# Expert output stage: the combine sums regrouped into 256-column pieces, with their y_rows buffer, PSUM banks, loads, stores and last-unit ending reworked

A Trainium2 kernel in raw Bass, reviewed for correctness before it was run.

## The reference

~~~python
import numpy as np
import jax
import jax.numpy as jnp
def _softmax(x, axis=-1):
    return jax.nn.softmax(x, axis=axis)
def _gelu(x):
    return jax.nn.gelu(x, approximate=True)
def _silu(x):
    return jax.nn.silu(x)
def _sigmoid(x):
    return jax.nn.sigmoid(x)
def _layernorm(x, axis=-1, eps=1e-05):
    m = jnp.mean(x, axis=axis, keepdims=True)
    v = jnp.var(x, axis=axis, keepdims=True)
    return (x - m) / jnp.sqrt(v + eps)
def _scatter_add(tgt, idx, src, axis=0):
    return tgt.at[idx].add(src)
def _segment_sum(src, seg, n):
    return jax.ops.segment_sum(src, seg, n)
kernel_name = 'mk_xattn_ffn_d1_seqx_r2_0ffeea'
def setup_inputs(seed: int=0):
    np.random.seed(seed)
    _w = jnp.asarray
    def _rec_inputs():
        import jax
        import jax.numpy as jnp
        _rk = jax.random.key(seed)
        x = -0.0002928 + 1 * jax.random.normal(jax.random.fold_in(_rk, 1), (4, 1024, 512), jnp.float32)
        _lenS = 1024 - jax.random.randint(jax.random.fold_in(_rk, 7), (4,), 0, max(1, 1024 // 4) + 1, jnp.int32)
        _lenS2 = 1024 - jax.random.randint(jax.random.fold_in(_rk, 8), (4,), 0, max(1, 1024 // 4) + 1, jnp.int32)
        _ctx_1024P = jax.random.normal(jax.random.fold_in(_rk, 11), (4, 16, 512), jnp.float32)
        _ctx_1024c = jax.random.dirichlet(jax.random.fold_in(_rk, 511), 0.3 * jnp.ones((16,), jnp.float32), (4, 1024))
        _ctx_1024t = jnp.einsum('bsk,bkd->bsd', _ctx_1024c, _ctx_1024P)
        _ctx_1024t = _ctx_1024t * jax.lax.rsqrt(jnp.mean(jnp.square(_ctx_1024t)) + 1e-12) * 0.953939
        ctx_1024 = -1.39393e-06 + 0.999914 * (_ctx_1024t + 0.3 * jax.random.normal(jax.random.fold_in(_rk, 611), (4, 1024, 512), jnp.float32))
        return (x, ctx_1024)
    x, ctx_1024 = _rec_inputs()
    def _L0_xattn_setup():
        import jax, jax.numpy as jnp
        import numpy as np
        EMBED_PHI = 512
        EMBED_F = 512
        HIDDEN_F = 512
        N_HEADS = 16
        B, S = (2, 1024)
        key = jax.random.key(seed)
        ks = jax.random.split(key, 9)
        sphi = 1.0 / np.sqrt(EMBED_PHI)
        sf = 1.0 / np.sqrt(EMBED_F)
        sh = 1.0 / np.sqrt(HIDDEN_F)
        return {'q': jax.random.normal(ks[0], (B, S, EMBED_PHI), jnp.float32), 'k': jax.random.normal(ks[1], (B, S, EMBED_PHI), jnp.float32), 'v': jax.random.normal(ks[2], (B, S, EMBED_F), jnp.float32), 'Wq': jax.random.normal(ks[3], (HIDDEN_F, EMBED_PHI), jnp.float32) * sphi, 'Wk': jax.random.normal(ks[4], (HIDDEN_F, EMBED_PHI), jnp.float32) * sphi, 'Wv': jax.random.normal(ks[5], (HIDDEN_F, EMBED_F), jnp.float32) * sf, 'bv': jax.random.normal(ks[6], (HIDDEN_F,), jnp.float32) * sf, 'Wo': jax.random.normal(ks[7], (EMBED_F, HIDDEN_F), jnp.float32) * sh, 'bo': jax.random.normal(ks[8], (EMBED_F,), jnp.float32) * sh}
    _L0_xattn_all = _L0_xattn_setup()
    _L0_xattn_in = {k: v for k, v in _L0_xattn_all.items() if k in ('Wq', 'Wk', 'Wv', 'bv', 'Wo', 'bo')}
    del _L0_xattn_all
    def _L0_ffn_setup():
        import jax, jax.numpy as jnp
        import numpy as np
        DM = 512
        NEXPERTS = 32
        EXPERTSETS = 4
        EXPERTSIZE = 32
        BATCH, SEQ = (4, 1024)
        key = jax.random.key(seed)
        k0, k1, k2, k3 = jax.random.split(key, 4)
        scale = 0.02
        x = jax.random.normal(k0, (BATCH, SEQ, DM), jnp.float32)
        controller = jax.random.normal(k1, (DM, NEXPERTS, EXPERTSETS), jnp.float32) * scale
        f1 = jax.random.normal(k2, (DM, NEXPERTS, EXPERTSETS, EXPERTSIZE), jnp.float32) * scale
        bias = jnp.zeros((NEXPERTS, EXPERTSETS, EXPERTSIZE), jnp.float32)
        f2 = jax.random.normal(k3, (NEXPERTS, EXPERTSETS, EXPERTSIZE, DM), jnp.float32) * scale
        return {'x': x, 'controller': controller, 'f1': f1, 'bias': bias, 'f2': f2}
    _L0_ffn_all = _L0_ffn_setup()
    _L0_ffn_in = {k: v for k, v in _L0_ffn_all.items() if k in ('controller', 'f1', 'bias', 'f2')}
    del _L0_ffn_all
    return {'x': x, 'ctx_1024': ctx_1024, 'L0_xattn_Wq': _L0_xattn_in['Wq'], 'L0_xattn_Wk': _L0_xattn_in['Wk'], 'L0_xattn_Wv': _L0_xattn_in['Wv'], 'L0_xattn_bv': _L0_xattn_in['bv'], 'L0_xattn_Wo': _L0_xattn_in['Wo'], 'L0_xattn_bo': _L0_xattn_in['bo'], 'L0_ffn_controller': _L0_ffn_in['controller'], 'L0_ffn_f1': _L0_ffn_in['f1'], 'L0_ffn_bias': _L0_ffn_in['bias'], 'L0_ffn_f2': _L0_ffn_in['f2']}
def reference(x, ctx_1024, L0_xattn_Wq, L0_xattn_Wk, L0_xattn_Wv, L0_xattn_bv, L0_xattn_Wo, L0_xattn_bo, L0_ffn_controller, L0_ffn_f1, L0_ffn_bias, L0_ffn_f2):
    import jax
    import jax.numpy as jnp
    def _L0_xattn_ref(q, k, v, Wq, Wk, Wv, bv, Wo, bo):
        import jax, jax.numpy as jnp
        import numpy as np
        EMBED_PHI = 512
        EMBED_F = 512
        HIDDEN_F = 512
        N_HEADS = 16
        B, S = (2, 1024)
        Bq, Sq, _ = q.shape
        hd = HIDDEN_F // N_HEADS
        scale = 1.0 / np.sqrt(hd)
        qh = (q @ Wq.T).reshape(Bq, Sq, N_HEADS, hd).transpose(0, 2, 1, 3)
        kh = (k @ Wk.T).reshape(Bq, Sq, N_HEADS, hd).transpose(0, 2, 1, 3)
        vh = (v @ Wv.T + bv).reshape(Bq, Sq, N_HEADS, hd).transpose(0, 2, 1, 3)
        scores = jnp.einsum('bhsd,bhtd->bhst', qh, kh) * scale
        mask = jnp.triu(jnp.ones((Sq, Sq), dtype=bool), k=0).at[0, 0].set(False)
        scores = jnp.where(mask, -jnp.inf, scores)
        probs = jax.nn.softmax(scores, axis=-1)
        out = jnp.einsum('bhst,bhtd->bhsd', probs, vh)
        out = out.transpose(0, 2, 1, 3).reshape(Bq, Sq, HIDDEN_F)
        return out @ Wo.T + bo
    def _L0_ffn_ref(x, controller, f1, bias, f2):
        import jax, jax.numpy as jnp
        import numpy as np
        DM = 512
        NEXPERTS = 32
        EXPERTSETS = 4
        EXPERTSIZE = 32
        BATCH, SEQ = (4, 1024)
        B, L, d = x.shape
        t = controller.shape[1]
        g = L // t
        grouped = x.reshape(B, g, t, d)
        logits = jnp.einsum('bgtd,des->bgtes', grouped, controller)
        tie = jnp.linspace(0.0, 1e-06, t, dtype=logits.dtype).reshape(t, 1, 1)
        logits = logits + tie
        perm = (logits == jnp.max(logits, axis=-3, keepdims=True)).astype(x.dtype)
        perm = jax.lax.stop_gradient(perm)
        dispatched = jnp.einsum('bgtd,bgtes->bgesd', grouped, perm)
        inner = jax.nn.relu(jnp.einsum('bgesd,desf->bgesf', dispatched, f1) + bias)
        intermediate = jnp.einsum('bgesf,esfd->bgesd', inner, f2)
        out = jnp.einsum('bgesd,bgtes->bgtd', intermediate, perm)
        return out.reshape(B, L, d)
    x = x + _L0_xattn_ref(_layernorm(x, axis=-1), ctx_1024, ctx_1024, L0_xattn_Wq, L0_xattn_Wk, L0_xattn_Wv, L0_xattn_bv, L0_xattn_Wo, L0_xattn_bo)
    x = x + _L0_ffn_ref(_layernorm(x, axis=-1), L0_ffn_controller, L0_ffn_f1, L0_ffn_bias, L0_ffn_f2)
    return x
_drawn_inputs = setup_inputs
def setup_inputs(seed=0):
    import zlib
    import numpy as np
    out = dict(_drawn_inputs(seed))
    spreads = {'L0_ffn_bias': (0.0, 0.588)}
    factors = {}
    for name, (base, spread) in spreads.items():
        noise = np.random.default_rng([zlib.crc32(name.encode()), seed]).standard_normal(out[name].shape)
        drawn = base * np.exp(spread * noise) if base else spread * noise
        out[name] = jnp.asarray(drawn.astype(out[name].dtype))
    for name, factor in factors.items():
        out[name] = (out[name] * factor).astype(out[name].dtype)
    return out
~~~

## The kernel before

This version passed the check below.

Parts that the change does not touch are left out, as marked.

~~~python
from contextlib import ExitStack
import concourse.bass as bass
from concourse import mybir
F32 = mybir.dt.float32
F32R = mybir.dt.float32r
BF16 = mybir.dt.bfloat16
ALU = mybir.AluOpType
ACT = mybir.ActivationFunctionType
AX = mybir.AxisListType
P = 128
B, S, D = 4, 1024, 512
H, HD = 16, 32
HG = 4
NG = H // HG
T = B * S
CH = 512
NCH = T // CH
KD = D // P
TT = CH // P
E, ES = 32, 4
NE = E * ES
F = 32
GT = E
NGR = T // GT
E4 = NE // 4
EPS = 1e-5
SCALE = float(HD) ** -0.5
MASKED = -1e30
SLOTS = 3
class Plan:
    pass
def scratch(nc):
    m = Plan()
    m.q_hi = nc.dram_tensor("q_hi", (NG, P, T), F32).ap()
    m.q_lo = nc.dram_tensor("q_lo", (NG, P, T), F32).ap()
    m.k_hi = nc.dram_tensor("k_hi", (NG, P, T), F32).ap()
    m.k_lo = nc.dram_tensor("k_lo", (NG, P, T), F32).ap()
    m.mean_rstd = nc.dram_tensor("mean_rstd_rows", (NCH, TT, 2, P), F32).ap()
    m.v = nc.dram_tensor("v_rows", (T, D), F32).ap()
    m.o = nc.dram_tensor("o_t", (NG, P, T), F32).ap()
    m.pick = nc.dram_tensor("pick_rows", (T // P, NE, P), F32).ap()
    m.x2 = nc.dram_tensor("x_mid", (T, D), F32).ap()
    m.xn = nc.dram_tensor("x_mid_norm", (T, D), F32).ap()
# ... lines 44 to 46 left out
def router_of(nc, ctx, a, m, keep, homes):
    NT = T // P
    GQ = P // GT
    CHAIN = 7
    XR = 3
    MID, END = 2, 3
    F1_PARTS = 4
    def sem(name):
        return ctx.enter_context(nc.semaphore(name))
    def put(name, shape, dt, offset):
        return nc.alloc_sbuf_tensor_at(name, shape, dt, offset=offset)
    TILE = KD * D * 4
    ROWS = XR * D * 4
# ... lines 60 to 86 left out
    A, TB, LB, DB = 0, 2, 4, 6
# ... lines 88 to 128 left out
    def sync(sp):
        def load_o(i):
            if i == NT * 3 // 4:
                for stored in homes.o_stored:
                    sp.wait_ge(stored, homes.o_count)
            if i >= 2 * XR:
                sp.wait_ge(o_lo_done, i - 2 * XR + 1)
# ... lines 136 to 138 left out
        def load_x(i):
            if i >= XR:
                sp.wait_ge(x2_done, i - XR + 1)
            sp.dma_start(xb[:, i % XR], x_src[i]).then_inc(x_loaded[i % XR], 16)
        def second_quarter(h):
            n = NT // 2
            for u in range(XR):
                sp.wait_ge(xn_stored[u], 16 * len(range(u, (h + 1) * n, XR)))
            if h == 1:
                sp.wait_ge(keep.raw_in, 16)
            sp.dma_start(keep.raw[1][:, h * n * P:(h + 1) * n * P].rearrange("p (i d) -> p i d", d=P),
                         m.xn.rearrange("(i p) (k d) -> k p i d", p=P, d=P)[1, :, h * n:(h + 1) * n]).then_inc(keep.raw_in, 16)
        for s in range(NT + END):
            if s + XR < NT:
                load_o(s + XR)
            if 0 < s <= NT:
                sp.wait_ge(x2_done, s)
                sp.dma_start(x2_dst[s - 1], x2[:, (s - 1) % XR]).then_inc(x2_stored[(s - 1) % XR], 16)
                if s - 1 + XR < NT:
                    load_x(s - 1 + XR)
            if s >= END:
                sp.wait_ge(pick_t_done, s - END + 1)
                sp.dma_start(m.pick[s - END], pick_t[:, (s - END) % XR]).then_inc(pick_stored[(s - END) % XR], 16)
            if 0 < s <= NT:
                sp.wait_ge(xn_done, s)
# ... lines 164 to 166 left out
            if s % 3 == 2 and s // 3 < 2 * F1_PARTS:
                k, part = divmod(s // 3, F1_PARTS)
                cols = slice(part * NE * F // F1_PARTS, (part + 1) * NE * F // F1_PARTS)
                sp.dma_start(keep.f1[:, k, cols], f1_src[k, :, cols]).then_inc(f1_early, 16)
            if s == NT * 3 // 4:
                second_quarter(0)
# ... lines 173 to 186 left out
    def scalar_weights(act):
        act.wait_ge(const_in, 16 * 5)
        act.copy(wo_hi[:], wo_raw[:]).then_inc(wo_split, 1)
    def scalar_tiles(act):
        for i in range(XR):
            act.wait_ge(o_loaded[i], 16)
            act.copy(o_hi[:, i], o_raw[:, i]).then_inc(o_hi_done, 1)
    def scalar(act):
        def o_part(i):
            act.wait_ge(o_loaded[i % XR], (i // XR) * 16 + 16)
            if i >= XR:
                act.wait_ge(attended, i - XR + 1)
            act.copy(o_hi[:, i % XR], o_raw[:, i % XR]).then_inc(o_hi_done, 1)
        for s in range(NT + END):
            mid, end = s - MID, s - END
# ... lines 202 to 204 left out
            if 0 <= mid < NT:
                act.wait_ge(turned, mid + 1)
                if mid >= 2:
                    act.wait_ge(routed, mid - 1)
                act.copy(xn_t[:, mid % 2], bank[:, TB + mid % 2]).then_inc(xn_t_done, 1)
            if 0 < s <= NT:
                act.wait_ge(xn_done, s)
                act.copy(keep.x0[:, s - 1], xn[:, (s - 1) % XR, 0:P]).then_inc(x0_done, 1)
            if XR <= s + 2 < NT:
                o_part(s + 2)
            if 0 <= end:
                act.wait_ge(pick_turned, end + 1)
                act.copy(keep.pick_tok[:, end], bank[:, DB + end % 2, 0:NE]).then_inc(pick_kept, 1)
    def vector_weights(dve):
        dve.wait_ge(const_in, 16 * 5)
# ... lines 220 to 225 left out
    def vector(dve):
        def link(i, n, ins):
            ins.then_inc(chain, 1)
            dve.wait_ge(chain, i * CHAIN + n)
        grouped = "p (g t) -> p g t"
        def add_tie(i):
            dve.wait_ge(routed, i + 1)
            if i > 0:
                dve.wait_ge(pick_t_done, i)
            dve.tensor_tensor(bank[:, LB + i % 2, 0:P].rearrange(grouped, g=GQ),
                              bank[:, LB + i % 2, 0:P].rearrange(grouped, g=GQ),
# ... lines 237 to 242 left out
        def choose(i):
# ... lines 244 to 247 left out
            dve.tensor_tensor(pick_t[:, i % XR].rearrange(grouped, g=GQ),
                              bank[:, LB + i % 2, 0:P].rearrange(grouped, g=GQ),
                              best[:].unsqueeze(2).broadcast_to([P, GQ, GT]),
                              ALU.is_equal).then_inc(pick_t_done, 1)
        def add_input(i):
            dve.wait_ge(attended, i + 1)
# ... lines 254 to 256 left out
            dve.tensor_tensor(x2[:, i % XR], bank[:, A + i % 2], xb[:, i % XR],
                              ALU.add).then_inc(x2_done, 1)
        def spread(i):
            dve.wait_ge(x2_done, i + 1)
            dve.bn_stats(stats[:], x2[:, i % XR]).then_inc(chain, 1)
        def moments(i):
            dve.wait_ge(chain, i * CHAIN + 1)
# ... lines 264 to 268 left out
        def apply(i):
# ... lines 270 to 273 left out
            if i >= XR:
                dve.wait_ge(xn_stored[i % XR], (i // XR) * 16)
                dve.wait_ge(turned, i - XR + 1)
                dve.wait_ge(x0_done, i - XR + 1)
            dve.tensor_scalar(xn[:, i % XR], x2[:, i % XR], mv[:, 0:1], rstd[:], ALU.subtract,
                              ALU.mult).then_inc(xn_done, 1)
# ... lines 280 to 296 left out
    def tensor(pe, taken, all_taken):
# ... lines 298 to 306 left out
        for s in range(NT + END):
            mid, end = s - MID, s - END
            if s < NT:
# ... lines 310 to 313 left out
                if s >= 2:
                    pe.wait_ge(x2_done, s - 1)
                project_out(s, range(0, KD // 2))
            if 0 <= mid < NT:
                pe.wait_ge(xn_done, mid + 1)
                if mid >= 2:
                    pe.wait_ge(xn_t_done, mid - 1)
                for k in range(KD):
                    mm = pe.transpose(bank[:, TB + mid % 2, k * P:(k + 1) * P], xn[:, mid % XR, k * P:(k + 1) * P],
                                      ident[:])
                mm.then_inc(turned, 1)
            if s < NT:
                project_out(s, range(KD // 2, KD)).then_inc(attended, 1)
            if 0 <= end:
                if end == 0:
                    pe.wait_ge(taken, all_taken)
                pe.wait_ge(pick_t_done, end + 1)
                if end >= 2:
                    pe.wait_ge(pick_kept, end - 1)
                pe.transpose(bank[:, DB + end % 2, 0:P], pick_t[:, end % XR], ident[:]).then_inc(pick_turned, 1)
            if 0 <= mid < NT:
                pe.wait_ge(xn_t_done, mid + 1)
                if mid >= 2:
                    pe.wait_ge(pick_t_done, mid - 1)
                for k in range(KD):
                    mm = pe.matmul(bank[:, LB + mid % 2, 0:P], ctl[:, k], xn_t[:, mid % 2, k],
                                   start=(k == 0), stop=(k == KD - 1))
                mm.then_inc(routed, 1)
    router = Plan()
    router.sync_weights, router.sync_tiles, router.sync = sync_weights, sync_tiles, sync
# ... lines 344 to 352 left out
def experts_of(nc, ctx, a, m, kept, router, bank):
    NT = T // P
    GQ = P // GT
    TS = 4
    SETS = NT // TS
    EQ = 4
    NQ = E4 // EQ
    UT = 4
    XR, SR = 3, 4
    HALVES = 2
    DH = D // HALVES
    UNITS = B * HALVES
    CHUNKS = DH // P
    IDX = NE // 4
    MQ = IDX // 4
    PAIRS = MQ
    RING = 3
    ONCE = 32
    SUM = 2 * RING
    LAST = 2
    SUMS = [(h * CHUNKS + ch, b * 2 + w) for h in range(HALVES) for b in range(B) for ch in range(CHUNKS) for w in range(2)]
    def sem(name):
        return ctx.enter_context(nc.semaphore(name))
    inner, pick_tok, x0, f1, bias = kept.inner, kept.pick_tok, kept.x0, kept.f1, kept.bias
    raw, raw_in = kept.raw, kept.raw_in
    wide, x2, o_sum = kept.wide, kept.x2_in, kept.o_sum
    disp = wide[:].rearrange("p (e g) -> p e g", e=NE)
    y = [wide[:, i * IDX * DH:(i + 1) * IDX * DH].rearrange("p (d i) -> p d i", i=IDX) for i in range(2)]
    y_rows = [nc.alloc_sbuf_tensor_at(f"y_rows{i}", [P, GT // 2, P, 2], F32, offset=at)
              for i, at in enumerate((kept.at["raw1"], kept.at["f1"] + NE * F * 4))]
    pick = nc.alloc_sbuf_tensor_at("pick_exp", [P, T // P, NE], F32, offset=kept.at["pick"])
    f2 = [t.rearrange("p (e d) -> p e d", d=D)
          for t in (kept.spare[:], x0[:].rearrange("p i d -> p (i d)"), raw[0][:], f1[:, 0])]
    PIECE = E4 // len(f2)
    gathered = sem("gathered")
    taken_a = sem("taken_a")
    taken_v = sem("taken_v")
    hidden = sem("hidden")
    inner_done = sem("inner_done")
    paced = [sem("paced0"), sem("paced1")]
    f2_late = [sem(f"f2_late{i}") for i in range(len(f2))]
    PIECES = (("rows2", 4), ("f2_0", 2), ("f1_2", 4), ("f2_1", 2), ("rows3", 4), ("f1_3", 4), ("f2_2", 2), ("f2_3", 2), ("pick", 4))
    FIRST_PIECE = {name: sum(n for _, n in PIECES[:i]) for i, (name, _) in enumerate(PIECES)}
    COUNT = dict(PIECES)
# ... lines 397 to 402 left out
    stored = [sem(f"out_stored{i}") for i in range(SR)]
    active = sem("inner_active")
    made = sem("y_made")
    kept_y = sem("y_kept")
    turned = sem("y_turned")
    last_turned = sem("y_last_turned")
    summed = sem("summed")
    sum_kept = sem("sum_kept")
    added = sem("added")
    added_last = sem("added_last")
    xn_src = m.xn.rearrange("(i p) (k d) -> k p i d", p=P, d=P)
    f1_src = a.f1.rearrange("(k p) (e f) -> k p (e f)", p=P, f=F)
    x2_src = m.x2.rearrange("(u n p) (c d) -> c u p n d", n=UT, p=P, d=P)
    o_dst = a.out.rearrange("b s d -> (b s) d").rearrange("(u n p) (c d) -> c u p n d", n=UT, p=P, d=P)
    p_src = m.pick.rearrange("i e t -> e i t")
    f2_src = a.f2.rearrange("p (i e) d -> i p e d", e=PIECE)
    def sync(sp):
        def issue(name, part, to, of):
            n = FIRST_PIECE[name] + part
            if n >= 2:
                sp.wait_ge(paced[n % 2], 16 * (n // 2))
            sp.dma_start(to, of).then_inc(paced[n % 2], 16)
        def load_rows(k):
            sp.wait_ge(gathered, (k - 1) * SETS)
            for q in range(4):
                issue(f"rows{k}", q, raw[k % 2][:, q * T // 4:(q + 1) * T // 4].rearrange("p (i d) -> p i d", d=P),
# ... lines 429 to 439 left out
            elif i == 3:
                sp.wait_ge(hidden, (KD - 1) * NQ)
            for q in range(2):
                es = slice(q * PIECE // 2, (q + 1) * PIECE // 2)
                issue(f"f2_{i}", q, f2[i][:, es, 0:DH], f2_src[i][:, es, 0:DH])
        def load_late(i):
            for q in range(2):
                es = slice(q * PIECE // 2, (q + 1) * PIECE // 2)
                sp.dma_start(f2[i][:, es, DH:D], f2_src[i][:, es, DH:D]).then_inc(f2_late[i], 16)
        def load_x(v):
            if v >= XR:
                sp.wait_ge(added, v - XR + 1)
            sp.dma_start(x2[:, v % XR], x2_src[SUMS[v][0], SUMS[v][1]]).then_inc(x_in[v % XR], 16)
        def store(v):
            if v < len(SUMS) - LAST:
                sp.wait_ge(added, v + 1)
            else:
                sp.wait_ge(added_last, v - len(SUMS) + LAST + 1)
            sp.dma_start(o_dst[SUMS[v][0], SUMS[v][1]], o_sum[:, v % SR]).then_inc(stored[v % SR], 16)
        sp.wait_ge(raw_in, 32)
        sp.wait_ge(router.x2_done, NT)
        sp.wait_ge(router.pick_t_done, NT)
        sp.wait_ge(router.pick_kept, NT)
        load_rows(2)
        for u, stored_x2 in enumerate(router.x2_stored):
            sp.wait_ge(stored_x2, 16 * len(range(u, NT, len(router.x2_stored))))
        for v in range(XR):
            load_x(v)
        load_f2(0)
        load_f1(2)
        load_f2(1)
# ... lines 471 to 475 left out
        for u, stored_pick in enumerate(router.pick_stored):
            sp.wait_ge(stored_pick, 16 * len(range(u, NT, len(router.pick_stored))))
        for h in range(4):
            issue("pick", h, pick[:, h * (NT // 4):(h + 1) * (NT // 4)], p_src[:, h * (NT // 4):(h + 1) * (NT // 4)])
# ... lines 480 to 485 left out
        for i in range(SR):
            sp.wait_ge(stored[i], 16 * (len(SUMS) // SR))
    def gpsimd(pool):
        for v in range(len(SUMS) - LAST):
            pool.wait_ge(x_in[v % XR], 16 * (v // XR + 1))
            pool.wait_ge(sum_kept, v + 1)
            pool.tensor_tensor(o_sum[:, v % SR], o_sum[:, v % SR], x2[:, v % XR], ALU.add).then_inc(added, 1)
    def gathered_rows(n, half):
        groups = slice(half * GQ // 2, (half + 1) * GQ // 2)
        return (disp[:, :, n * TS * GQ:(n + 1) * TS * GQ].rearrange("p e (t g) -> p e t g", g=GQ)[:, :, :, groups],
                bank[:, n % 2 * GQ:(n % 2 + 1) * GQ].rearrange("p g (t e) -> p e t g", t=TS)[:, :, :, groups])
    def tiles_left(eng):
        for stored_tiles in (router.x2_stored, router.xn_stored, router.pick_stored):
            for u, left in enumerate(stored_tiles):
                eng.wait_ge(left, 16 * len(range(u, NT, len(stored_tiles))))
    def scalar(act):
        def activate(n):
            act.wait_ge(inner_done, (KD - 1) * NQ + n + 1)
            part = inner[:, n * EQ:(n + 1) * EQ]
            act.activation(part, part, ACT.Relu).then_inc(active, 1)
        def keep(u, pair):
            n, mp, qp = u * PAIRS + pair, pair // 2, pair % 2
            act.wait_ge(made, n + 1)
            if pair == 0 and u >= 2:
                act.wait_ge(turned, (u - 1) * CHUNKS)
            to = y[u % 2][:, :, pair * 4:pair * 4 + 4].rearrange("p d (m q) -> p d m q", q=2)
            act.copy(to, bank[:, n % RING * 2:n % RING * 2 + 2].rearrange("p q (m d) -> p d m q", m=2)).then_inc(kept_y, 1)
        def keep_sum(v):
            act.wait_ge(summed, v + 1)
            if v >= SR:
                act.wait_ge(stored[v % SR], 16 * (v // SR))
            act.copy(o_sum[:, v % SR].rearrange("p n d -> p (n d)"), bank[:, SUM + v % 2]).then_inc(sum_kept, 1)
        tiles_left(act)
        act.wait_ge(router.pick_t_done, NT)
        act.wait_ge(router.xn_done, NT)
        for k in range(KD):
            for n in range(SETS):
                act.wait_ge(gathered, k * SETS + n + 1)
                if k > 0 and n == 0:
                    act.wait_ge(hidden, k * NQ)
                act.copy(*gathered_rows(n, 0)).then_inc(taken_a, 1)
        for n in range(NQ):
            activate(n)
        for pair in range(PAIRS):
            keep(0, pair)
        for u in range(UNITS):
            for pair in range(PAIRS):
                if u + 1 < UNITS:
                    keep(u + 1, pair)
                if pair < 2 and u > 0:
                    keep_sum(u * 2 * CHUNKS - 2 + pair)
                elif 4 <= pair < 6 and u != UNITS - 2:
                    keep_sum(u * 2 * CHUNKS + pair - 4)
            if u == UNITS - 2:
                for w in range(2):
                    keep_sum(u * 2 * CHUNKS + w)
    def vector(dve):
        def add_up(k, n):
            part = inner[:, n * EQ:(n + 1) * EQ]
            got = bank[:, n].rearrange("p (e g) -> p e g", e=EQ)
            dve.wait_ge(hidden, k * NQ + n + 1)
            if k == 0:
                dve.tensor_tensor(part, got, bias[:, n * EQ:(n + 1) * EQ].unsqueeze(2).broadcast_to([P, EQ, NGR]),
                                  ALU.add).then_inc(inner_done, 1)
            else:
                dve.wait_ge(inner_done, (k - 1) * NQ + n + 1)
                dve.tensor_tensor(part, got, part, ALU.add).then_inc(inner_done, 1)
        def turn(u, ch):
            dve.wait_ge(kept_y, (u + 1) * PAIRS)
            if u > 0:
                dve.wait_ge(summed, ((u - 1) * CHUNKS + ch) * 2 + 2)
            for d in range(0, P, ONCE):
                ins = dve.transpose(y_rows[ch][:, :, d:d + ONCE].rearrange("p a d b -> p d a b"),
                                    y[u % 2][:, ch * P + d:ch * P + d + ONCE])
                if u == UNITS - 1 and (d + ONCE) % (P // 2) == 0:
                    ins.then_inc(last_turned, 1)
            if u < UNITS - 1:
                ins.then_inc(turned, 1)
        tiles_left(dve)
        dve.wait_ge(router.x0_done, NT)
        dve.wait_ge(router.f1_early, router.f1_count)
        for k in range(KD):
            for n in range(SETS):
                dve.wait_ge(gathered, k * SETS + n + 1)
                if k > 0 and n == 0:
                    dve.wait_ge(hidden, k * NQ)
                dve.tensor_copy(*gathered_rows(n, 1)).then_inc(taken_v, 1)
            for n in range(NQ):
                add_up(k, n)
        for u in range(UNITS):
            for ch in range(CHUNKS):
                turn(u, ch)
        for v in range(len(SUMS) - LAST, len(SUMS)):
            dve.wait_ge(x_in[v % XR], 16 * (v // XR + 1))
            dve.wait_ge(stored[v % SR], 16 * (v // SR))
            dve.wait_ge(summed, v + 1)
            dve.tensor_tensor(o_sum[:, v % SR].rearrange("p n d -> p (n d)"), bank[:, SUM + v % 2],
                              x2[:, v % XR].rearrange("p n d -> p (n d)"), ALU.add).then_inc(added_last, 1)
    def tensor(pe):
        def gather(k, n):
            if k == 1:
                pe.wait_ge(raw_in, n // (SETS // 2) * 16 + 16)
            elif k > 1 and n % 2 == 0:
                landed(pe, f"rows{k}", n // 2 + 1)
            if n >= 2:
                pe.wait_ge(taken_a, k * SETS + n - 1)
                pe.wait_ge(taken_v, k * SETS + n - 1)
            elif k > 0:
                pe.wait_ge(inner_done, (k - 1) * NQ + (n + 1) * GQ)
            for t in range(TS):
                i = n * TS + t
                rows = x0[:, i] if k == 0 else raw[k % 2][:, i * P:(i + 1) * P]
                for g in range(GQ):
                    part = slice(g * GT, (g + 1) * GT)
                    mm = pe.matmul(bank[:, n % 2 * GQ + g, t * NE:(t + 1) * NE], rows[part], pick_tok[part, i],
                                   start=True, stop=True, tile_position=(g * GT, 0))
            mm.then_inc(gathered, 1)
        def layer_one(k):
            if k == 0:
# ... lines 605 to 609 left out
            for n in range(NQ):
                for e in range(EQ):
                    for q in range(4):
                        es = e * IDX + n // 2 * 8 + q // 2 * 4 + n % 2 * 2 + q % 2
                        mm = pe.matmul(bank[q * F:(q + 1) * F, n, e * NGR:(e + 1) * NGR],
                                       f1[:, k % 2, es * F:(es + 1) * F], disp[:, es], start=True, stop=True,
                                       tile_position=(0, q * F), skip_group_check=True)
                mm.then_inc(hidden, 1)
        def make(u, pair):
            b, h, mp, qp = u % B, u // B, pair // 2, pair % 2
            n = u * PAIRS + pair
# ... lines 621 to 626 left out
            if n >= RING:
                pe.wait_ge(kept_y, n - RING + 1)
            else:
                pe.wait_ge(inner_done, (KD - 1) * NQ + n * 2 + 2)
            for i in range(2):
                for q in range(qp * 2, qp * 2 + 2):
                    part = slice(q * F, (q + 1) * F)
                    for c in range(4):
                        e = (mp * 2 + i) * 4 + c
                        mm = pe.matmul(bank[c * GT:(c + 1) * GT, n % RING * 2 + q % 2, i * DH:(i + 1) * DH],
                                       inner[part, e, b * GT:(b + 1) * GT], f2[e // PIECE][part, e % PIECE, h * DH:(h + 1) * DH],
                                       start=True, stop=True, tile_position=(q * F, c * GT), skip_group_check=True)
            mm.then_inc(made, 1)
        def combine(u, ch):
            for w in range(2):
                v = (u * CHUNKS + ch) * 2 + w
                if v == 0:
                    landed(pe, "pick")
                    pe.wait_ge(inner_done, KD * NQ)
                if w == 0:
                    pe.wait_ge(turned, u * CHUNKS + ch + 1)
                if v >= 2:
                    pe.wait_ge(sum_kept, v - 1)
                for n in range(UT):
                    i = SUMS[v][1] * UT + n
                    for g in range(GQ):
                        mm = pe.matmul(bank[g * GT:(g + 1) * GT, SUM + v % 2, n * P:(n + 1) * P],
                                       pick[:, i, g * GT:(g + 1) * GT], y_rows[ch][:, ((w * UT + n) * GQ + g) // 2, :, g % 2],
                                       start=True, stop=True, tile_position=(0, g * GT))
                mm.then_inc(summed, 1)
        pe.wait_ge(router.pick_kept, NT)
        pe.wait_ge(router.x0_done, NT)
        pe.wait_ge(router.x2_done, NT)
        pe.wait_ge(router.xn_t_done, NT)
        pe.wait_ge(router.pick_t_done, NT)
        def combine_last(ch):
            for part in range(2):
                pe.wait_ge(last_turned, ch * 2 + part + 1)
                cols = slice(part * P // 2, (part + 1) * P // 2)
                for w in range(2):
                    v = ((UNITS - 1) * CHUNKS + ch) * 2 + w
                    pe.wait_ge(sum_kept, v - 1)
                    for n in range(UT):
                        i = SUMS[v][1] * UT + n
                        for g in range(GQ):
                            mm = pe.matmul(bank[g * GT:(g + 1) * GT, SUM + v % 2, n * P + part * P // 2:n * P + (part + 1) * P // 2],
                                           pick[:, i, g * GT:(g + 1) * GT], y_rows[ch][:, ((w * UT + n) * GQ + g) // 2, cols, g % 2],
                                           start=True, stop=True, tile_position=(0, g * GT))
                    if part == 1:
                        mm.then_inc(summed, 1)
        for k in range(KD):
            for n in range(SETS):
                gather(k, n)
            layer_one(k)
        for pair in range(PAIRS):
            make(0, pair)
        for u in range(UNITS):
            for pair in range(PAIRS):
                if u + 1 < UNITS:
                    make(u + 1, pair)
                if pair == 1 and u > 0:
                    combine(u - 1, 1)
                if u < UNITS - 2 and pair == 4:
                    combine(u, 0)
            if u == UNITS - 2:
                combine(u, 0)
            elif u == UNITS - 1:
                combine_last(0)
        combine_last(1)
    experts = Plan()
    experts.sync, experts.gpsimd, experts.scalar = sync, gpsimd, scalar
    experts.vector, experts.tensor = vector, tensor
    return experts
def project_attend_route(nc, a, m, keep):
    NIT = B * NG
    ST = S // P
    R = 3 * HD
    NB = CH // 32
    LOADS = 10 * 16
    STEPS = [(0, 0), (0, 3), (0, 1), (0, 2)] + [(1, j) for j in (4, 0, 5, 1, 6, 2, 7, 3)]
    NS = len(STEPS)
    SPAN = [(max(CH * sh, P * j), CH * (sh + 1) - max(CH * sh, P * j)) for sh, j in STEPS]
    TOGETHER = [CH // w if w <= CH // 2 else 1 for _, w in SPAN]
    UNITS = [HG // n for n in TOGETHER]
    UNIT0 = [sum(UNITS[:k]) for k in range(NS + 1)]
    DIAG = [k for k, (sh, j) in enumerate(STEPS) if P * j >= CH * sh]
    FIRST = [(1, 0), (3, 1), (3, 2), (0, 2), (0, 3), (2, 3), (1, 2), (0, 0), (3, 0), (3, 3), (0, 1), (2, 2), (1, 3),
             (1, 1), (2, 0), (2, 1)]
    LATE = [(0, 5, 1), (1, 6, 0), (2, 7, 1), (1, 7, 0), (3, 4, 0), (2, 5, 0), (0, 4, 1), (1, 6, 1), (3, 5, 1),
# ... lines 716 to 718 left out
    CHUNKS = [(h, i, 0, (i + 1) * P, True) for h, i in FIRST]
    EARLY = len(CHUNKS)
# ... lines 721 to 723 left out
    NC = len(CHUNKS)
    TRIED = [sum(c[3] for c in CHUNKS[:n] if c[4]) for n in range(NC + 1)]
    GROUPS = [[k, k + 1] for k in range(0, NS, 2)]
    SLOTS_P = 4
    MASK0 = {k: sum(UNITS[i] for i in DIAG[:n]) for n, k in enumerate(DIAG)}
    MASKS = sum(UNITS[k] for k in DIAG)
    FULL = [k for k, (sh, j) in enumerate(STEPS) if P * j < CH * sh]
    JOINS = len(FULL) - 1
    FULL_AFTER = {6: 1, 8: 2, 10: 3}
    INVERSIONS = {1: 1, 3: 0}
    TURN_SLOT = 2
    SHARE = [[2, 1, 3, 0, 0, 0, 0, 0], [1, 2, 1, 1, 1, 0, 0, 2], [2, 1, 1, 0, 1, 1, 0, 2], [2, 0, 1, 0, 1, 1, 2, 0],
# ... lines 736 to 738 left out
    PER = [sum(share) for share in SHARE]
    EARLY_AT = 1 + min(g for g in range(len(GROUPS)) if sum(PER[:g + 1]) >= EARLY)
    TAKES = [PER] * (NIT - 1) + [[0] * len(GROUPS)]
# ... lines 742 to 746 left out
    SPOTS = [(c, at) for c in range(3, NCH - 1) for at in (0, 1, 4, 5, 6, 7, 8, 9, 10, 11)] + [(NCH - 1, at) for at in range(8)]
    assert len(SPOTS) == NC
    OURS = {spot: n for n, spot in enumerate(SPOTS)}
    TURN_AT = SPOTS[EARLY + 1]
    AHEAD = [(k, h) for k in GROUPS[0] for h in range(HG)]
    RINGS = {}
# ... lines 753 to 755 left out
    with ExitStack() as ctx:
        def sb(name, shape, dt):
            return ctx.enter_context(nc.sbuf_tensor(name, shape, dt))
        def put(name, shape, dt, offset):
            return nc.alloc_sbuf_tensor_at(name, shape, dt, offset=offset)
        def sem(name):
            return ctx.enter_context(nc.semaphore(name))
# ... lines 763 to 800 left out
        TILE = KD * CH * 4
# ... lines 802 to 829 left out
        bank = ctx.enter_context(nc.psum_tensor("p2_bank", [P, 8, 512], F32))
        SHARED, AHEAD_BANKS = 6, 3
        OB, DB = 6, 7
        VB, FB, KB = 0, 2, 4
# ... lines 834 to 899 left out
        GPC = 12
        APC = 8
        CHAIN = 8
        HALVES = [slice(0, KD // 2), slice(KD // 2, KD)]
# ... lines 904 to 938 left out
        def fetch_q(eng, it, half, done):
            b, g, slot = it // NG, it % NG, it % SLOTS
            for n, part in enumerate((m.q_hi, m.q_hi, m.q_lo)):
                src = part.rearrange("g (h p) (b s) -> b g p h s", p=HD, b=B)[b, g, :, :, half * CH:(half + 1) * CH]
                eng.dma_start(qs[slot][n * HD:(n + 1) * HD, half].bitcast(F32), src).then_inc(done, 16)
        def fetch_k(eng, it, cols, done):
            b, g, slot = it // NG, it % NG, it % SLOTS
            for n, part in enumerate((m.k_hi, m.k_lo, m.k_hi)):
                src = part.rearrange("g (h p) (b s) -> b g p h s", p=HD, b=B)[b, g, :, :, cols]
                eng.dma_start(ks[slot][n * HD:(n + 1) * HD, :, cols].bitcast(F32), src).then_inc(done, 16)
        def fetch_v(eng, it):
            src = m.v.rearrange("(b t p) (g n) -> b g p t n", b=B, p=P, g=NG)[it // NG, it % NG]
# ... lines 951 to 957 left out
        with nc.Block() as block:
            @block.sync
            def _(sp):
                def moments_out(c):
                    sp.wait_ge(turned, c + 1)
                    for b in range(P // 32):
                        sp.dma_start(row_out[c][b], mv_t[b * 32:b * 32 + TT * 2]).then_inc(spread_out, 16)
# ... lines 965 to 975 left out
                for k in range(KD):
                    sp.dma_start(c_in[:, k], cr[0][:, k]).then_inc(piece_in[k], 16)
                    sp.dma_start(w_raw[:, 1, k], wr[1][:, k]).then_inc(piece_in[k], 16)
                sp.dma_start(x_in[:], xr[0]).then_inc(x_loaded, 16)
                sp.dma_start(w_raw[:, 2], wr[2]).then_inc(w_in[2], 16)
                sp.dma_start(bv_row[:], a.bv.unsqueeze(0).broadcast_to([P, D])).then_inc(bv_in, 16)
# ... lines 982 to 987 left out
                for c in range(NCH):
                    if c + 1 < NCH:
                        sp.wait_ge(chain, c * CHAIN + 1)
                        sp.dma_start(x_in[:], xr[c + 1]).then_inc(x_loaded, 16)
                        if c == 0:
                            sp.wait_ge(piece_lo, 2 * KD)
# ... lines 994 to 1058 left out
            def _(pool):
# ... lines 1060 to 1082 left out
                def join(it, n):
                    if n == 1 and it > 0:
                        pool.wait_ge(step_done, it * NS)
                    for h in range(HG):
# ... lines 1087 to 1089 left out
                        first = pt[:, FULL[0] % SLOTS_P, h] if n == 1 else p_sum[:, h]
                        pool.tensor_tensor(p_sum[:, h], first, pt[:, FULL[n] % SLOTS_P, h], ALU.add).then_inc(joined, 1)
                def divide(it, half):
                    pool.wait_ge(spread, it * 2 + half + 1)
# ... lines 1094 to 1111 left out
            def _(dve):
                def link(c, n, ins):
                    ins.then_inc(chain, 1)
                    dve.wait_ge(chain, c * CHAIN + n)
                def moments(c):
# ... lines 1117 to 1124 left out
                    link(c, 3, dve.tensor_scalar(ve[:], mv[:, 0:TT, 1], EPS, None, ALU.add))
                def rstd(c, first):
                    dve.wait_ge(sd_ready, c + 1)
                    link(c, 4, dve.reciprocal(r0[:], sd[:]))
# ... lines 1129 to 1132 left out
                    if not first:
                        dve.wait_ge(spread_out, 64 * c)
                    dve.transpose(mv_t[:], mv[:].rearrange("p t n -> p (t n)")).then_inc(turned, 1)
                xq = x_t[:].rearrange("p k (t s) -> p k t s", t=TT)
                def normalise(c):
# ... lines 1138 to 1163 left out
                def maximum(n):
# ... lines 1165 to 1174 left out
                    if diag:
# ... lines 1176 to 1180 left out
                        dve.tensor_tensor_reduce(scrap, got, ban0[:] if i == 0 else ban[:, CH - w:CH],
                                                 1.0, -3e38, ALU.add, ALU.max, to[:, col:col + 1]).then_inc(mx_read, 1)
                    else:
                        dve.tensor_reduce(to[:, col:col + 1], got, AX.X, ALU.max).then_inc(mx_read, 1)
                    if c == NC - 1:
                        dve.wait_ge(mx_read, n + 1)
# ... lines 1187 to 1203 left out
                weight_lo(1, 0)
                def ours(c, at):
                    if (c, at) in OURS:
                        if OURS[c, at] == 0:
# ... lines 1208 to 1210 left out
                def inner_lo(c):
                    for n, half in enumerate(HALVES):
                        dve.wait_ge(t_hi_done, c * 2 + n + 1)
                        dve.tensor_tensor(t_lo[:, half], x_t[:, half], t_hi[:, half].bitcast(F32),
                                          ALU.subtract).then_inc(t_lo_done, 1)
                def body(c, first, last, spots):
                    for g in range(NG):
                        if g == 2 and not first:
# ... lines 1219 to 1274 left out
            def _(act):
                def weight_hi(i):
                    act.wait_ge(w_in[i], 16)
                    act.copy(w_hi[:, i], w_raw[:, i]).then_inc(w_hi_done, 1)
                def chunk_sd(c):
                    act.wait_ge(chain, c * CHAIN + 3)
# ... lines 1281 to 1288 left out
                def take(it, half):
                    act.wait_ge(values_done, it * 2 + half + 1)
                    if it > 0:
                        act.wait_ge(divided, it * 2 + half - 1)
                    act.copy(o_sb[:, half], bank[:, OB]).then_inc(o_read, 1)
                    act.wait_ge(step_done, it * NS + (4 if half == 0 else NS))
                    act.copy(d_sb[:, half], bank[:, DB]).then_inc(o_read, 1)
                def exponential(it, k, u):
                    w, m = SPAN[k][1], TOGETHER[k]
# ... lines 1298 to 1309 left out
                for k in range(KD):
                    act.wait_ge(piece_in[k], 32)
                    act.copy(c_hi[:, k], c_in[:, k]).then_inc(piece_hi, 1)
                    act.copy(w_hi[:, 1, k], w_raw[:, 1, k]).then_inc(piece_hi, 1)
                chunk_sd(0)
                weight_hi(2)
                weight_hi(0)
                def body(c, first, last, spots):
                    for g in range(NG):
                        act.wait_ge(filled, c * GPC + g + 1)
# ... lines 1320 to 1532 left out
def build(nc, a, m):
    with ExitStack() as ctx:
# ... lines 1535 to 1549 left out
        keep.raw_in = ctx.enter_context(nc.semaphore("xn_raw_in"))
# ... lines 1551 to 1585 left out
def kernel(**inputs):
# ... lines 1587 to 1591 left out
    for name, x in layout(**inputs).items():
        arrays["in_" + name] = x
        a.__dict__[name] = nc.dram_tensor("in_" + name, x.shape, mybir.dt.from_np(x.dtype), kind="ExternalInput").ap()
    a.out = nc.dram_tensor("out", (B, S, D), F32, kind="ExternalOutput").ap()
# ... lines 1596 to 1599 left out
~~~

## The change

Each combine sum now covers two token tiles by a whole 256-column half instead of four tiles by 128 columns. Each combine matmul before the last unit therefore streams both chunks at once (256 columns), and the DMAs for the residual and the output move 1 KiB runs. The two `y_rows` buffers become one tensor across the second half of `f1` and `raw1`. The last unit spreads its four sums over banks 6, 7, 4 and 5, so it can start on each transposed piece as it lands, and the Vector engine finishes the last three sums itself.

~~~diff
--- before.py
+++ after.py
@@ -368,19 +368,24 @@
     PAIRS = MQ
     RING = 3
     ONCE = 32
     SUM = 2 * RING
-    LAST = 2
-    SUMS = [(h * CHUNKS + ch, b * 2 + w) for h in range(HALVES) for b in range(B) for ch in range(CHUNKS) for w in range(2)]
+    LAST = 3
+    SUMS = [(h, b * 2 + w, m) for h in range(HALVES) for b in range(B) for w in range(2) for m in range(2)]
+    PER_UNIT = 4
     def sem(name):
         return ctx.enter_context(nc.semaphore(name))
     inner, pick_tok, x0, f1, bias = kept.inner, kept.pick_tok, kept.x0, kept.f1, kept.bias
     raw, raw_in = kept.raw, kept.raw_in
     wide, x2, o_sum = kept.wide, kept.x2_in, kept.o_sum
     disp = wide[:].rearrange("p (e g) -> p e g", e=NE)
     y = [wide[:, i * IDX * DH:(i + 1) * IDX * DH].rearrange("p (d i) -> p d i", i=IDX) for i in range(2)]
-    y_rows = [nc.alloc_sbuf_tensor_at(f"y_rows{i}", [P, GT // 2, P, 2], F32, offset=at)
-              for i, at in enumerate((kept.at["raw1"], kept.at["f1"] + NE * F * 4))]
+    y_rows = nc.alloc_sbuf_tensor_at("y_rows", [P, CHUNKS, GT // 2, P, 2], F32, offset=kept.at["f1"] + NE * F * 4)
+    assert kept.at["raw1"] == kept.at["f1"] + 2 * NE * F * 4
+    def wide_rows(tile):
+        return tile.rearrange("p n d -> p (n d)").rearrange("p (n d) -> p n d", n=2)
+    def sum_bank(v):
+        return SUM + v % 2 - (2 if v >= len(SUMS) - 2 else 0)
     pick = nc.alloc_sbuf_tensor_at("pick_exp", [P, T // P, NE], F32, offset=kept.at["pick"])
     f2 = [t.rearrange("p (e d) -> p e d", d=D)
           for t in (kept.spare[:], x0[:].rearrange("p i d -> p (i d)"), raw[0][:], f1[:, 0])]
     PIECE = E4 // len(f2)
@@ -411,10 +416,10 @@
     added = sem("added")
     added_last = sem("added_last")
     xn_src = m.xn.rearrange("(i p) (k d) -> k p i d", p=P, d=P)
     f1_src = a.f1.rearrange("(k p) (e f) -> k p (e f)", p=P, f=F)
-    x2_src = m.x2.rearrange("(u n p) (c d) -> c u p n d", n=UT, p=P, d=P)
-    o_dst = a.out.rearrange("b s d -> (b s) d").rearrange("(u n p) (c d) -> c u p n d", n=UT, p=P, d=P)
+    x2_src = m.x2.rearrange("(u m n p) (c d) -> c u m p n d", m=2, n=2, p=P, d=DH)
+    o_dst = a.out.rearrange("b s d -> (b s) d").rearrange("(u m n p) (c d) -> c u m p n d", m=2, n=2, p=P, d=DH)
     p_src = m.pick.rearrange("i e t -> e i t")
     f2_src = a.f2.rearrange("p (i e) d -> i p e d", e=PIECE)
     def sync(sp):
         def issue(name, part, to, of):
@@ -448,15 +453,15 @@
                 sp.dma_start(f2[i][:, es, DH:D], f2_src[i][:, es, DH:D]).then_inc(f2_late[i], 16)
         def load_x(v):
             if v >= XR:
                 sp.wait_ge(added, v - XR + 1)
-            sp.dma_start(x2[:, v % XR], x2_src[SUMS[v][0], SUMS[v][1]]).then_inc(x_in[v % XR], 16)
+            sp.dma_start(wide_rows(x2[:, v % XR]), x2_src[SUMS[v]]).then_inc(x_in[v % XR], 16)
         def store(v):
             if v < len(SUMS) - LAST:
                 sp.wait_ge(added, v + 1)
             else:
                 sp.wait_ge(added_last, v - len(SUMS) + LAST + 1)
-            sp.dma_start(o_dst[SUMS[v][0], SUMS[v][1]], o_sum[:, v % SR]).then_inc(stored[v % SR], 16)
+            sp.dma_start(o_dst[SUMS[v]], wide_rows(o_sum[:, v % SR])).then_inc(stored[v % SR], 16)
         sp.wait_ge(raw_in, 32)
         sp.wait_ge(router.x2_done, NT)
         sp.wait_ge(router.pick_t_done, NT)
         sp.wait_ge(router.pick_kept, NT)
@@ -513,9 +518,9 @@
         def keep_sum(v):
             act.wait_ge(summed, v + 1)
             if v >= SR:
                 act.wait_ge(stored[v % SR], 16 * (v // SR))
-            act.copy(o_sum[:, v % SR].rearrange("p n d -> p (n d)"), bank[:, SUM + v % 2]).then_inc(sum_kept, 1)
+            act.copy(o_sum[:, v % SR].rearrange("p n d -> p (n d)"), bank[:, sum_bank(v)]).then_inc(sum_kept, 1)
         tiles_left(act)
         act.wait_ge(router.pick_t_done, NT)
         act.wait_ge(router.xn_done, NT)
         for k in range(KD):
@@ -531,15 +536,10 @@
         for u in range(UNITS):
             for pair in range(PAIRS):
                 if u + 1 < UNITS:
                     keep(u + 1, pair)
-                if pair < 2 and u > 0:
-                    keep_sum(u * 2 * CHUNKS - 2 + pair)
-                elif 4 <= pair < 6 and u != UNITS - 2:
-                    keep_sum(u * 2 * CHUNKS + pair - 4)
-            if u == UNITS - 2:
-                for w in range(2):
-                    keep_sum(u * 2 * CHUNKS + w)
+            for v in range(u * PER_UNIT, min((u + 1) * PER_UNIT, len(SUMS) - LAST)):
+                keep_sum(v)
     def vector(dve):
         def add_up(k, n):
             part = inner[:, n * EQ:(n + 1) * EQ]
             got = bank[:, n].rearrange("p (e g) -> p e g", e=EQ)
@@ -552,11 +552,11 @@
                 dve.tensor_tensor(part, got, part, ALU.add).then_inc(inner_done, 1)
         def turn(u, ch):
             dve.wait_ge(kept_y, (u + 1) * PAIRS)
             if u > 0:
-                dve.wait_ge(summed, ((u - 1) * CHUNKS + ch) * 2 + 2)
+                dve.wait_ge(summed, u * PER_UNIT)
             for d in range(0, P, ONCE):
-                ins = dve.transpose(y_rows[ch][:, :, d:d + ONCE].rearrange("p a d b -> p d a b"),
+                ins = dve.transpose(y_rows[:, ch, :, d:d + ONCE].rearrange("p a d b -> p d a b"),
                                     y[u % 2][:, ch * P + d:ch * P + d + ONCE])
                 if u == UNITS - 1 and (d + ONCE) % (P // 2) == 0:
                     ins.then_inc(last_turned, 1)
             if u < UNITS - 1:
@@ -578,9 +578,9 @@
         for v in range(len(SUMS) - LAST, len(SUMS)):
             dve.wait_ge(x_in[v % XR], 16 * (v // XR + 1))
             dve.wait_ge(stored[v % SR], 16 * (v // SR))
             dve.wait_ge(summed, v + 1)
-            dve.tensor_tensor(o_sum[:, v % SR].rearrange("p n d -> p (n d)"), bank[:, SUM + v % 2],
+            dve.tensor_tensor(o_sum[:, v % SR].rearrange("p n d -> p (n d)"), bank[:, sum_bank(v)],
                               x2[:, v % XR].rearrange("p n d -> p (n d)"), ALU.add).then_inc(added_last, 1)
     def tensor(pe):
         def gather(k, n):
             if k == 1:
@@ -636,64 +636,47 @@
                         mm = pe.matmul(bank[c * GT:(c + 1) * GT, n % RING * 2 + q % 2, i * DH:(i + 1) * DH],
                                        inner[part, e, b * GT:(b + 1) * GT], f2[e // PIECE][part, e % PIECE, h * DH:(h + 1) * DH],
                                        start=True, stop=True, tile_position=(q * F, c * GT), skip_group_check=True)
             mm.then_inc(made, 1)
-        def combine(u, ch):
-            for w in range(2):
-                v = (u * CHUNKS + ch) * 2 + w
+        def add_choices(v, ch, cols, last):
+            to = bank[:, sum_bank(v)].rearrange("p (n c d) -> p n c d", n=2, c=CHUNKS)
+            for n in range(2):
+                i = SUMS[v][1] * UT + SUMS[v][2] * 2 + n
+                for g in range(GQ):
+                    row = ((i % (2 * UT)) * GQ + g) // 2
+                    part = slice(g * GT, (g + 1) * GT)
+                    mm = pe.matmul(to[part, n, ch, cols], pick[:, i, part], y_rows[:, ch, row, cols, g % 2],
+                                   start=True, stop=True, tile_position=(0, g * GT))
+            if last:
+                mm.then_inc(summed, 1)
+        def combine(u):
+            pe.wait_ge(turned, (u + 1) * CHUNKS)
+            for v in range(u * PER_UNIT, (u + 1) * PER_UNIT):
                 if v == 0:
                     landed(pe, "pick")
                     pe.wait_ge(inner_done, KD * NQ)
-                if w == 0:
-                    pe.wait_ge(turned, u * CHUNKS + ch + 1)
                 if v >= 2:
                     pe.wait_ge(sum_kept, v - 1)
-                for n in range(UT):
-                    i = SUMS[v][1] * UT + n
-                    for g in range(GQ):
-                        mm = pe.matmul(bank[g * GT:(g + 1) * GT, SUM + v % 2, n * P:(n + 1) * P],
-                                       pick[:, i, g * GT:(g + 1) * GT], y_rows[ch][:, ((w * UT + n) * GQ + g) // 2, :, g % 2],
-                                       start=True, stop=True, tile_position=(0, g * GT))
-                mm.then_inc(summed, 1)
-        pe.wait_ge(router.pick_kept, NT)
-        pe.wait_ge(router.x0_done, NT)
-        pe.wait_ge(router.x2_done, NT)
-        pe.wait_ge(router.xn_t_done, NT)
-        pe.wait_ge(router.pick_t_done, NT)
-        def combine_last(ch):
-            for part in range(2):
-                pe.wait_ge(last_turned, ch * 2 + part + 1)
-                cols = slice(part * P // 2, (part + 1) * P // 2)
-                for w in range(2):
-                    v = ((UNITS - 1) * CHUNKS + ch) * 2 + w
-                    pe.wait_ge(sum_kept, v - 1)
-                    for n in range(UT):
-                        i = SUMS[v][1] * UT + n
-                        for g in range(GQ):
-                            mm = pe.matmul(bank[g * GT:(g + 1) * GT, SUM + v % 2, n * P + part * P // 2:n * P + (part + 1) * P // 2],
-                                           pick[:, i, g * GT:(g + 1) * GT], y_rows[ch][:, ((w * UT + n) * GQ + g) // 2, cols, g % 2],
-                                           start=True, stop=True, tile_position=(0, g * GT))
-                    if part == 1:
-                        mm.then_inc(summed, 1)
+                add_choices(v, slice(0, CHUNKS), slice(0, P), True)
+        def combine_last():
+            first = (UNITS - 1) * PER_UNIT
+            pe.wait_ge(kept_y, UNITS * PAIRS)
+            pe.wait_ge(sum_kept, first)
+            for n, (ch, cols) in enumerate(((0, slice(0, P)), (1, slice(0, P // 2)), (1, slice(P // 2, P)))):
+                pe.wait_ge(last_turned, n + 2)
+                for v in range(first, first + PER_UNIT):
+                    add_choices(v, slice(ch, ch + 1), cols, n == 2)
         for k in range(KD):
             for n in range(SETS):
                 gather(k, n)
             layer_one(k)
         for pair in range(PAIRS):
             make(0, pair)
-        for u in range(UNITS):
+        for u in range(UNITS - 1):
             for pair in range(PAIRS):
-                if u + 1 < UNITS:
-                    make(u + 1, pair)
-                if pair == 1 and u > 0:
-                    combine(u - 1, 1)
-                if u < UNITS - 2 and pair == 4:
-                    combine(u, 0)
-            if u == UNITS - 2:
-                combine(u, 0)
-            elif u == UNITS - 1:
-                combine_last(0)
-        combine_last(1)
+                make(u + 1, pair)
+            combine(u)
+        combine_last()
     experts = Plan()
     experts.sync, experts.gpsimd, experts.scalar = sync, gpsimd, scalar
     experts.vector, experts.tensor = vector, tensor
     return experts
~~~

## The check

The check is the build for the chip, then a run in the instruction-level simulator with its race detector on. The run must end, and the outputs must be finite and agree with the reference within bounds. The ways it can end:

A. it passes
B. a data race: two accesses to the same memory (SBUF, PSUM or DRAM) that nothing orders, a PSUM bank conflict among them
C. a semaphore race: a wait that different increments can meet, or an increment or clear that is not ordered with a wait and can change what the wait sees
D. deadlock or hang: instructions wait on each other for ever, whether the build finds the cycle, the simulator stops, or the run times out
E. NaN or inf turns up in an output or on the way
F. wrong values: finite, but they differ from the reference by more than the check allows
G. a read of memory that was never written or still holds another tile's data, or an access out of bounds
H. the build refuses the kernel: no space, an operand or instruction that the hardware rules do not allow, or a check of the builder such as low-precision accumulation
I. the chip stops the program with an error

## The review, before the run

Constants: NT=32, UNITS=8, PAIRS=8, CHUNKS=2, 32 sums, PER_UNIT=4, LAST=3, RING=3, SUM=6.

**Indices and layout: safe.**
- `SUMS[v]` is (h, b*2+w, m), and v = 4u + 2w + m matches `u % B`, `u // B`.
- `i % (2 * UT)` is w*4+m*2+n, so `row` and `g % 2` select the same group as before.
- The bank viewed as (n c d) matches the [P, 2, 256] view from `wide_rows` and the new DRAM views.
- Each matmul writes at most 256 columns in one bank.

**y_rows: safe if the assert holds.** It takes 32768 bytes from `f1[1]` through `raw1`. DVE has waited on `gathered` and `hidden` for k=3 before the first turn. Later turns wait `summed >= u * PER_UNIT`, which covers both chunks of unit u-1.

**Sum banks: safe.**
- Ordinary sums alternate banks 6 and 7 behind `sum_kept >= v - 1`.
- Sums 28 to 31 use banks 6, 7, 4, 5. `kept_y >= 64` frees banks 4 and 5 (pair 62), and `sum_kept >= 28` frees 6 and 7.
- `last_turned` rises to 4. The waits 2, 3, 4 match ch0 whole, ch1 low half, ch1 high half.

**Counts: safe.**
- ACT keeps sums 0..28 and Pool adds 29. `load_x(31)` needs `added >= 29`.
- DVE does 29..31. `added_last` waits are 1, 2, 3; x_in waits are 160, 176, 176; stored waits are 112.
- `summed` ends at 32.

**Deadlock: none found.** `combine(u)` follows `make(u+1)`. ACT does `keep(u+1)` before the sums of u. `turn(u-1)` is already required by `combine(u-1)` before `make(u+1)`. The hidden position of `load_late` is a small unknown.

**Entry of the tensor stream: the least trusted place.** The rewrite also deletes five waits that stood between `combine` and `combine_last`: `pe.wait_ge(router.pick_kept, NT)` and those on `x0_done`, `x2_done`, `xn_t_done` and `pick_t_done`. No added line restores them. The first two gathers have no other guard. For k=0, `gather` waits on `taken_a`/`taken_v` only when n >= 2, and its other waits need k > 0.

What the router's own PE waits still cover:
- Banks 0 and 1: PE waited `xn_done` 32, and DVE issues `apply(31)` after `add_input(31)`. Covered.
- Banks 2 and 3: PE waited `xn_t_done` 32. Covered.
- Banks 4 and 5: the last pick transpose waited `pick_t_done` 32. Covered.
- x0: ACT copies `x0[31]` at s=32, before the copy that makes `pick_kept` 30. Covered.
- Banks 6 and 7: not covered. The last transpose (end=31) waits only `pick_kept >= end - 1`, which is 30. ACT copies 30 and 31 still have to read `bank[:, DB + end % 2, 0:NE]`, that is banks 6 and 7, columns 0..127.

`gather(0, 1)` writes `bank[:, n % 2 * GQ + g, t * NE:(t + 1) * NE]`, which is banks 4..7. At t=0 it hits columns 0..127 of banks 6 and 7 on all 128 partitions. These are the bytes ACT reads in those two copies.

Nothing makes PE wait for `pick_kept` 31 or 32 before this write. The first later link is `taken_a` in `gather(0, 2)`, which is too late. The sixteen matmuls of `gather(0, 0)` give the copies time, so the values would probably be right, but elapsed time is not an ordering. The Trainium skill's PSUM page says a TensorE write and a ScalarE read of one bank and quadrant need a semaphore between them.

A barrier between router and experts in the unseen build code would close this. The explicit router waits still present on the other engines (`dve.wait_ge(router.x0_done, NT)`, `act.wait_ge(router.xn_done, NT)`) suggest there is none.

**Numerics:** the same products are summed, and each output element is still one start/stop matmul. Every column is written before it is read.

Chances: A 9%, B 82%, C 1%, D 3%, E 0.5%, F 1.5%, G 1%, H 1.5%, I 0.5%.

Forecast: B.

## The result

The version failed with a data race.

~~~text
PsumBankConflict: PSUM bank conflict (core 0): PE WRITE(p2_bank) and the earlier Activation READ(p2_bank) both use PSUM bank 6, partitions 0-31, and nothing orders them: the earlier instruction is Activation instruction #969 and engine PE is only synchronized with Activation instructions through #968. Two engines may not access one 2048-byte PSUM bank within the same 32-partition quadrant at the same time, reads included and whether or not their bytes overlap (here partitions 0-127 on Activation and 0-127 on PE): the bank is one single-ported RAM per partition and the hardware does not arbitrate. On trn2 the NEFF runs to completion and NRT reports TRAINIUM_NC_ERROR_TYPE_PSUM_COLLISION (NRT_EXEC_COMPLETED_WITH_ERR, code 1004), a colliding read can return corrupted data and a colliding Activation or DVE write is mostly dropped; measured for every pairing of a PE write, an Activation read or write and a DVE read or write in one block, clean across quadrants and across banks. Order the two with a semaphore wait, or put them on different banks. (neuron-cc's scheduler fences such pairs, in a pass concourse does not run; Tile serializes the accesses to each PSUM bank.)
Prior Instruction I-8857 : ACT TensorCopy wait:S[pick_turned]>=31 out=[dt.float32@kept_pick_49_set+3840:[[4096, 128], [1, 128]]] in=[dt.float32@p2_bank_set+3072:[[4096, 128], [1, 128]]]  update:S[pick_kept]++1
Current Instruction I-16521 :  PE Matmult out=[dt.float32@p2_bank_set+3072:[[4096, 128], [1, 128]]] in=[dt.float32@kept_pick_49_set+262656:[[4096, 32], [1, 128]], dt.float32@kept_x0_50_set+262656:[[4096, 32], [1, 128]]] start_tensor_calc=True stop_tensor_calc=True tile_size=(32, 128) tile_position=(64, 0) 
~~~

## The repair

A later version passed the same check. Against the failing version:

~~~diff
--- before.py
+++ after.py
@@ -659,18 +659,23 @@
                 add_choices(v, slice(0, CHUNKS), slice(0, P), True)
         def combine_last():
             first = (UNITS - 1) * PER_UNIT
             pe.wait_ge(kept_y, UNITS * PAIRS)
             pe.wait_ge(sum_kept, first)
             for n, (ch, cols) in enumerate(((0, slice(0, P)), (1, slice(0, P // 2)), (1, slice(P // 2, P)))):
                 pe.wait_ge(last_turned, n + 2)
                 for v in range(first, first + PER_UNIT):
                     add_choices(v, slice(ch, ch + 1), cols, n == 2)
+        pe.wait_ge(router.pick_kept, NT)
+        pe.wait_ge(router.x0_done, NT)
+        pe.wait_ge(router.x2_done, NT)
+        pe.wait_ge(router.xn_t_done, NT)
+        pe.wait_ge(router.pick_t_done, NT)
         for k in range(KD):
             for n in range(SETS):
                 gather(k, n)
             layer_one(k)
         for pair in range(PAIRS):
             make(0, pair)
         for u in range(UNITS - 1):
             for pair in range(PAIRS):
                 make(u + 1, pair)
~~~

## Why

**The fault.** While replacing `combine` and the old `combine_last`, the change also removed five waits that stood between them in the tensor stream. They guarded the loop `for k in range(KD): ... gather(k, n)`, not the combine code. The one that mattered is `pe.wait_ge(router.pick_kept, NT)`.

**The earlier access.** In the router, ACT copies each turned pick tile out of PSUM with `act.copy(keep.pick_tok[:, end], bank[:, DB + end % 2, 0:NE])`. The tool's copy waits for `pick_turned` 31, so end = 30. Its output offset 3840 is 30 × 128, and its input offset 3072 is 6 × 512, which is bank 6 from column 0.

**The later access.** The matmul also writes offset 3072. Its operand offset 262656 is 64 × 4096 + 4 × 128, which means partition 64 and tile i = 4. Together with tile_position (64, 0), this is `gather(0, 1)` with t = 0 and g = 2. Its bank is `n % 2 * GQ + g` = 4 + 2 = 6, with the same 128 columns.

**What PE had waited for.**
- Its last wait on `pick_kept` is `pe.wait_ge(pick_kept, end - 1)` at end = 31. That is 30, reached by the copies for end 0 to 29.
- At s = 33 it waited for `xn_t_done` 32. In ACT's code order that copy (mid = 31) comes directly before the copy for end = 30 in the same trip.
- This agrees with the message, which has PE synchronized through #968 while the copy is #969.
- `gather(0, 0)` and `gather(0, 1)` wait for nothing, because their waits need `n >= 2` or `k > 0`. The first `taken_a` wait comes in `gather(0, 2)`, which is too late.

The copy for end = 31 reads bank 7, and `gather(0, 1)` with g = 3 writes bank 7. By the code this pair is equally unordered, but the run stopped at bank 6.

**The repair.** It puts the five waits back ahead of the gather loop and changes nothing else. `pe.wait_ge(router.pick_kept, NT)` needs all 32 copies finished, including 30 and 31. The increment rides on the copy itself, so the wait orders the real read before the write. It is a cure and does not merely silence the check.

On the code shown, the other four waits repeat orders that PE already has:
- `xn_t_done` 32 is waited for at s = 33.
- `pick_t_done` 32 is waited for at end = 31.
- `x2_done` 32 lies behind `xn_done` 32.
- `x0_done` 32 lies, in ACT's order, before the copy that makes `pick_kept` 30.

Restoring only the `pick_kept` wait should therefore be enough (not run).

**What has nothing to do with it.** The regrouped `SUMS`, the single `y_rows`, `sum_bank`, `wide_rows`, `LAST = 3` and the new combine order all remain in the version that passed.

**What is not settled.** The runs do not show whether the failing version would have produced right values, or whether PE and ACT would really have met in bank 6. They also do not separate the five restored waits from one another.

## On a chip

It can do harm: the Trainium skill's PSUM page reports that a TensorE write meeting a ScalarE read in one bank and quadrant raises `PSUM_COLLISION` (status 1004) and gives the reader mostly wrong data, here the pick tile that later gathers and, through them, the sums depend on. By the code, a PE write that finished before a late copy would also put gathered rows into `pick_tok`, since the columns are the same. Neither outcome is certain on a given run, because `gather(0, 0)` and two further matmuls come first and no chip run is shown.

## The review in hindsight

The forecast was right, in both the letter and the place. The deciding step was to treat the five deleted waits as a change of their own and ask, bank by bank, which order survived without each of them. That left one gap: "The last transpose (end=31) waits only `pick_kept >= end - 1`, which is 30."

The review then computed the banks of `gather(0, 1)` as 4 to 7 and matched columns 0 to 127 of banks 6 and 7 with the two copies still open. The tool names exactly one of these pairs: bank 6, the copy for end = 30.

The review also declined to count the sixteen matmuls of `gather(0, 0)` as an order. On this pair its open point was a possible barrier in the left-out build code. It inferred from the explicit router waits on the other engines that there was none, and the message confirms that nothing orders the pair.

## What to carry to other kernels

When a rewrite replaces whole functions, list every wait in the deleted lines and find which later code each one guarded; a wait standing between two function definitions belongs to the stream that runs after them. Where one stage hands its PSUM banks to the next, compare the last count the writer has waited for with the total number of reads: a ring wait such as `end - 1` by itself leaves the last two reads uncovered. Check this by bank and quadrant, because the PSUM rule covers reads against writes even where the bytes differ.
